# Edge-count blocks of the GNN megakernel: narrower destination windows, smaller one-hot sets, two count tiles and a new block schedule

A Trainium2 kernel in raw Bass, reviewed for correctness before it was run.

## The reference

~~~python
import numpy as np
import jax
import jax.numpy as jnp
def _softmax(x, axis=-1):
    return jax.nn.softmax(x, axis=axis)
def _gelu(x):
    return jax.nn.gelu(x, approximate=True)
def _silu(x):
    return jax.nn.silu(x)
def _sigmoid(x):
    return jax.nn.sigmoid(x)
def _layernorm(x, axis=-1, eps=1e-05):
    m = jnp.mean(x, axis=axis, keepdims=True)
    v = jnp.var(x, axis=axis, keepdims=True)
    return (x - m) / jnp.sqrt(v + eps)
def _scatter_add(tgt, idx, src, axis=0):
    return tgt.at[idx].add(src)
def _segment_sum(src, seg, n):
    return jax.ops.segment_sum(src, seg, n)
kernel_name = 'mk_gnn_ffn_d1_gnn_r8_36dc0c'
def setup_inputs(seed: int=0):
    np.random.seed(seed)
    _w = jnp.asarray
    def _rec_inputs():
        import jax
        import jax.numpy as jnp
        _gk = jax.random.key(seed)
        x = -0.0002117 + 1 * jax.random.normal(jax.random.fold_in(_gk, 1), (1250, 1024), jnp.float32)
        src = jax.random.randint(jax.random.fold_in(_gk, 2), (40000,), 0, 1250, jnp.int32)
        dst = jnp.minimum((1250 * jax.random.uniform(jax.random.fold_in(_gk, 3), (40000,)) ** 2.0).astype(jnp.int32), 9999)
        _o = jnp.argsort(dst, stable=True)
        src = src[_o]
        dst = dst[_o]
        return (x, src, dst)
    x, src, dst = _rec_inputs()
    def _L0_gnn_setup():
        import jax, jax.numpy as jnp
        import numpy as np
        N_NODES = 3125
        N_EDGES = 50000
        D = 1024
        def _sage_layer(h, edge_src, edge_dst, deg_inv, W_self, W_neigh, b):
            msg = h[edge_src]
            agg = jax.ops.segment_sum(msg, edge_dst, num_segments=h.shape[0])
            mean = agg * deg_inv[:, None]
            return h @ W_self + mean @ W_neigh + b
        key = jax.random.key(seed)
        ks = jax.random.split(key, 8)
        s = 1.0 / np.sqrt(D)
        return {'x': jax.random.normal(ks[0], (N_NODES, D), dtype=jnp.float32), 'edge_src': jax.random.randint(ks[1], (N_EDGES,), 0, N_NODES, dtype=jnp.int32), 'edge_dst': jax.random.randint(ks[2], (N_EDGES,), 0, N_NODES, dtype=jnp.int32), 'W_self0': jax.random.normal(ks[3], (D, D), dtype=jnp.float32) * s, 'W_neigh0': jax.random.normal(ks[4], (D, D), dtype=jnp.float32) * s, 'b0': jnp.zeros((D,), dtype=jnp.float32), 'W_self1': jax.random.normal(ks[5], (D, D), dtype=jnp.float32) * s, 'W_neigh1': jax.random.normal(ks[6], (D, D), dtype=jnp.float32) * s, 'b1': jnp.zeros((D,), dtype=jnp.float32)}
    _L0_gnn_all = _L0_gnn_setup()
    _L0_gnn_in = {k: v for k, v in _L0_gnn_all.items() if k in ('W_self0', 'W_neigh0', 'b0', 'W_self1', 'W_neigh1', 'b1')}
    del _L0_gnn_all
    def _L0_ffn_setup():
        import jax, jax.numpy as jnp
        import numpy as np
        import math
        BETA = 0.9
        THRESHOLD = 1.0
        NUM_STEPS = 5
        ALPHA = 2.0
        @jax.custom_vjp
        def spike_fn(u):
            return (u > 0).astype(u.dtype)
        def _spike_fwd(u):
            return (spike_fn(u), u)
        def _spike_bwd(u, g):
            s = jnp.pi / 2.0 * ALPHA * u
            return (g * (ALPHA / 2.0) / (1.0 + s * s),)
        spike_fn.defvjp(_spike_fwd, _spike_bwd)
        key = jax.random.key(seed)
        k1, k2, k3 = jax.random.split(key, 3)
        n_embd = 1024
        x = jax.random.normal(k1, (4, 256, n_embd), dtype=jnp.float32)
        W_fc = jax.random.normal(k2, (4 * n_embd, n_embd), dtype=jnp.float32) / math.sqrt(n_embd)
        W_proj = jax.random.normal(k3, (n_embd, 4 * n_embd), dtype=jnp.float32) / math.sqrt(4 * n_embd)
        return {'x': x, 'W_fc': W_fc, 'W_proj': W_proj}
    _L0_ffn_all = _L0_ffn_setup()
    _L0_ffn_in = {k: v for k, v in _L0_ffn_all.items() if k in ('W_fc', 'W_proj')}
    del _L0_ffn_all
    return {'x': x, 'src': src, 'dst': dst, 'L0_gnn_W_self0': _L0_gnn_in['W_self0'], 'L0_gnn_W_neigh0': _L0_gnn_in['W_neigh0'], 'L0_gnn_b0': _L0_gnn_in['b0'], 'L0_gnn_W_self1': _L0_gnn_in['W_self1'], 'L0_gnn_W_neigh1': _L0_gnn_in['W_neigh1'], 'L0_gnn_b1': _L0_gnn_in['b1'], 'L0_ffn_W_fc': _L0_ffn_in['W_fc'], 'L0_ffn_W_proj': _L0_ffn_in['W_proj']}
def reference(x, src, dst, L0_gnn_W_self0, L0_gnn_W_neigh0, L0_gnn_b0, L0_gnn_W_self1, L0_gnn_W_neigh1, L0_gnn_b1, L0_ffn_W_fc, L0_ffn_W_proj):
    import jax
    import jax.numpy as jnp
    def _L0_gnn_ref(x, edge_src, edge_dst, W_self0, W_neigh0, b0, W_self1, W_neigh1, b1):
        import jax, jax.numpy as jnp
        import numpy as np
        N_NODES = 3125
        N_EDGES = 50000
        D = 1024
        def _sage_layer(h, edge_src, edge_dst, deg_inv, W_self, W_neigh, b):
            msg = h[edge_src]
            agg = jax.ops.segment_sum(msg, edge_dst, num_segments=h.shape[0])
            mean = agg * deg_inv[:, None]
            return h @ W_self + mean @ W_neigh + b
        N = x.shape[0]
        deg = jax.ops.segment_sum(jnp.ones_like(edge_dst, dtype=x.dtype), edge_dst, num_segments=N)
        deg_inv = 1.0 / jnp.maximum(deg, 1.0)
        h = jax.nn.relu(_sage_layer(x, edge_src, edge_dst, deg_inv, W_self0, W_neigh0, b0))
        out = _sage_layer(h, edge_src, edge_dst, deg_inv, W_self1, W_neigh1, b1)
        return out
    def _L0_ffn_ref(x, W_fc, W_proj):
        import jax, jax.numpy as jnp
        import numpy as np
        import math
        BETA = 0.9
        THRESHOLD = 1.0
        NUM_STEPS = 5
        ALPHA = 2.0
        @jax.custom_vjp
        def spike_fn(u):
            return (u > 0).astype(u.dtype)
        def _spike_fwd(u):
            return (spike_fn(u), u)
        def _spike_bwd(u, g):
            s = jnp.pi / 2.0 * ALPHA * u
            return (g * (ALPHA / 2.0) / (1.0 + s * s),)
        spike_fn.defvjp(_spike_fwd, _spike_bwd)
        h = jnp.square(jax.nn.relu(jnp.einsum('bsd,fd->bsf', x, W_fc)))
        y = jnp.einsum('bsf,df->bsd', h, W_proj)
        def step(mem, _):
            reset = jax.lax.stop_gradient(spike_fn(mem - THRESHOLD))
            mem_new = BETA * mem + y - reset * THRESHOLD
            spk = spike_fn(mem_new - THRESHOLD)
            return (mem_new, spk)
        mem0 = jnp.zeros_like(y)
        _, spks = jax.lax.scan(step, mem0, None, length=NUM_STEPS)
        return jnp.sum(spks, axis=0) / NUM_STEPS
    x = x + _L0_gnn_ref(_layernorm(x, axis=-1), src, dst, L0_gnn_W_self0, L0_gnn_W_neigh0, L0_gnn_b0, L0_gnn_W_self1, L0_gnn_W_neigh1, L0_gnn_b1)
    x = x + _L0_ffn_ref(_layernorm(x, axis=-1)[None], L0_ffn_W_fc, L0_ffn_W_proj)[0]
    return x
_drawn_inputs = setup_inputs
def setup_inputs(seed=0):
    import zlib
    import numpy as np
    out = dict(_drawn_inputs(seed))
    spreads = {'L0_gnn_b0': (0.0, 0.1), 'L0_gnn_b1': (0.0, 0.1)}
    factors = {}
    for name, (base, spread) in spreads.items():
        noise = np.random.default_rng([zlib.crc32(name.encode()), seed]).standard_normal(out[name].shape)
        drawn = base * np.exp(spread * noise) if base else spread * noise
        out[name] = jnp.asarray(drawn.astype(out[name].dtype))
    for name, factor in factors.items():
        out[name] = (out[name] * factor).astype(out[name].dtype)
    return out
~~~

## The kernel before

This version passed the check below.

Parts that the change does not touch are left out, as marked.

~~~python
from contextlib import ExitStack
import concourse.bass as bass
from concourse import mybir
F32 = mybir.dt.float32
F32R = mybir.dt.float32r
BF16 = mybir.dt.bfloat16
F16 = mybir.dt.float16
I32 = mybir.dt.int32
ALU = mybir.AluOpType
ACT = mybir.ActivationFunctionType
AX = mybir.AxisListType
ds = bass.ds
NODES, D, F, EDGES = 1250, 1024, 4096, 40000
P = 125
CHUNKS = EDGES // P
GROUP = 4
GROUPS = CHUNKS // GROUP
T = 128
TILES = (NODES + T - 1) // T
PADDED = TILES * T
LAST_ROWS = NODES - (TILES - 1) * T
KD = D // 128
HALF = 512
WINDOW = 32
SHIFT = 5
WINDOWS = PADDED // WINDOW
WINDOW_COLS = WINDOW * TILES
PER_TILE = T // WINDOW
FIRST_WINDOW = 7 * PER_TILE
COUNT_TILES = 1
SET = 3
HEAD_SET, LOOP_SETS = 0, (1, 2)
ACT_SET = 2
LOOP_CHUNKS = SET * len(LOOP_SETS)
PAD_CHUNKS = 8
NO_KEY = -1.0e6
HI, LO = 0, 1
EPS = 1e-5
LN_STEPS = 9
SAFE_GROUPS = 8.0
assert SAFE_GROUPS * GROUP * P <= 4095
STEPS, BETA, THRESHOLD = 5, 0.9, 1.0
F_TILE = 128
F_TILES = F // F_TILE
BLOCK = 4
BLOCKS = F_TILES // BLOCK
TURN_AT = 7
GROUPS_OF_TILES = ((0, 6, ((0, 384), (384, 384))), (6, 4, ((0, 3 * T + LAST_ROWS),)))
Y_START = 16
ADDED = (2 * GROUPS_OF_TILES[0][1] * BLOCKS, 2 * GROUPS_OF_TILES[1][1] * (BLOCKS - 1))
LIF_STEPS = 3 * (STEPS - 1) + 2
SPIKE_SLOTS = 13
MEM_STEPS = 2 * (STEPS - 1)
BOUND_ROW, SPREAD_AT = 2 * GROUPS, 2 * GROUPS + 2 * WINDOWS
A0_STORES = (5, 9)
PASSES = ((HI, HI), (HI, LO), (LO, HI))
A0, S0, G0, A1, S1, G1 = (TILES * stage for stage in range(6))
ORDER = {A0: list(range(TILES)), S0: [8, 9] + list(range(8)), A1: [8, 9] + list(range(8)),
         S1: [6, 7, 8, 9] + list(range(6))}
PHASE = {A0: 0, S0: 1, A1: 2, S1: 3}
BLOCK_SLOTS = {}
for _unit, _ks in [(A0 + 1, (6,))] + [(A0 + n, (3,)) for n in range(2, TILES)] + [(S0 + p, (0, 2, 4, 6)) for p in range(1, 8)] + [(S0 + 8, (0, 2, 4))]:
    for _k in _ks:
        BLOCK_SLOTS.setdefault(_unit, []).append((_k, sum(map(len, BLOCK_SLOTS.values()))))
assert sum(map(len, BLOCK_SLOTS.values())) == WINDOWS
def window_of(i):
    return (i + FIRST_WINDOW) % WINDOWS
def tile_of(i):
    return window_of(i) // PER_TILE
def blocks_of(unit):
    return [i for _, i in BLOCK_SLOTS.get(unit, [])]
def rows_of(n):
    return LAST_ROWS if n == TILES - 1 else T
def gnn_ffn(nc, x, dst_cols, src_cols, dst_rows, w_self0, w_neigh0, b0, w_self1, w_neigh1, b1,
            w_fc, w_proj, out):
    with ExitStack() as ctx:
        def sem(name):
            return ctx.enter_context(nc.semaphore(name))
        at_dram = nc.dram_tensor("at_dram", (TILES, T, TILES, T), F32, kind="Internal").ap()
        part_dram = [nc.dram_tensor(f"part{l}_dram", (TILES, T, D), F32, kind="Internal").ap() for l in range(2)]
        xt_dram = [nc.dram_tensor(f"xt{l}_dram", (TILES, 128, 2, KD, T), F32, kind="Internal").ap()
                   for l in range(2)]
        x2_dram = nc.dram_tensor("x2_dram", (128, KD, 2, GROUPS_OF_TILES[1][1] * T), F32, kind="Internal").ap()
        x1_dram = nc.dram_tensor("x1_dram", (PADDED, D), F32, kind="Internal").ap()
        cursor = [(nc.sbuf_base + 63) // 64 * 64]
        def at_address(address, name, shape, dt):
            return nc.alloc_sbuf_tensor_at(name, shape, dt, offset=address)
        def nbytes(shape, dt):
            n = 2 if dt in (BF16, F16) else 4
            for s in shape[1:]:
                n *= s
            return (n + 31) // 32 * 32
        def put(name, shape, dt):
            a = cursor[0]
            cursor[0] += nbytes(shape, dt)
            assert cursor[0] <= nc.sbuf_usable_end, (name, cursor[0], nc.sbuf_usable_end)
            return at_address(a, name, shape, dt)
        def put_from(address, *what):
            made = []
            cursor[0] = address
            for name, shape, dt in what:
                made.append(put(name, shape, dt))
            return made
        ident = put("ident", [128, 128], F32)
        ident_narrow = put("ident_narrow", [128, 128], BF16)
        at_sum = put("at_sum", [128, T], F32)
        dinv = put("dinv", [T, TILES], F32)
        ones_col = put("ones_col", [128, 1], F32)
        many = put("many", [1, 2], F32)
        many_int = put("many_int", [1, 2], I32)
        window_range = put("window_range", [1, 2 * WINDOWS], I32)
        eps_col = put("eps_col", [T, 1], F32)
        stats = put("stats", [T, 2, 2, 6], F32)
        mean_var = put("mean_var", [T, 2, 2], F32)
        std = put("std", [T, 2], F32)
        rstd = put("rstd", [T, 2], F32)
        newton = put("newton", [T, 2], F32)
        base = cursor[0]
        z = put("z", [128, TILES, 2, D], F32R)
        z_end = cursor[0]
        w = put("w", [128, KD, 2, D], F32R)
        w_end = cursor[0]
        w_landing = at_address(z_end, "w_landing", [128, KD, 2, D], F32)
        w_raw = put("w_raw", [128, 2, D], F32)
        xt_at = cursor[0]
        xt = [put(f"xt{j}", [128, 2, KD, T], F32R) for j in range(2)]
        rows = [put(f"rows{j}", [T, D], F32) for j in range(4)]
        rows_end = cursor[0]
        bias = put("bias", [T, D], F32)
        at_at = cursor[0]
        at = put_from(at_at, *((f"at{j}", [128, TILES, T], F32R) for j in range(2)))
        at_end = cursor[0]
        at_raw = [tile[:, :, :].bitcast(F32) for tile in at]
        counts_tile, edge_col, iota, zero_w, current, src_hot, key_hot, dist = put_from(
            at_at, ("counts_tile", [128, COUNT_TILES, TILES, T], F32),
            ("edge_col", [P, 2, CHUNKS + PAD_CHUNKS], F32), ("iota", [128, WINDOW_COLS], F16), ("zero_w", [P, T], F16),
            ("current", [P, 2, SET], F32), ("src_hot", [P, 3, SET, 128], BF16),
            ("key_hot", [P, 3, SET, WINDOW_COLS], BF16), ("dist", [P, SET, 128], BF16))
        (edge_int, tmp_int, key_part, dst_int, dst_rows_f, chunk_min, chunk_max, group_min, group_max, window_first,
         window_next, from_end, from_start, below, above, may_hold, bounds, bound_col, range_f, min_diag, ones_square,
         held_from, held, ones_narrow) = put_from(
            base + 7 * nbytes([128, 2, D], F32R),
            ("edge_int", [P, 2, CHUNKS], I32), ("tmp_int", [P, 3, CHUNKS], I32), ("key_part", [P, CHUNKS], F32),
            ("dst_int", [GROUPS, GROUP, P], I32), ("dst_rows_f", [GROUPS, GROUP, P], F32),
            ("chunk_min", [GROUPS, GROUP], F32), ("chunk_max", [GROUPS, GROUP], F32),
            ("group_min", [GROUPS, 1], F32), ("group_max", [GROUPS, 1], F32),
            ("window_first", [GROUPS, WINDOWS, GROUP], F32), ("window_next", [GROUPS, WINDOWS, GROUP], F32),
            ("from_end", [GROUPS, WINDOWS, GROUP], F32), ("from_start", [GROUPS, WINDOWS, GROUP], F32),
            ("below", [GROUPS, WINDOWS, GROUP], F32), ("above", [GROUPS, WINDOWS, GROUP], F32),
            ("may_hold", [GROUPS, WINDOWS, GROUP], F32), ("bounds", [GROUPS, 2, WINDOWS], F32),
            ("bound_col", [WINDOWS, 2], F32), ("range_f", [1, 2, WINDOWS], F32),
            ("min_diag", [GROUPS, GROUPS], F32), ("ones_square", [GROUPS, GROUPS], F32),
            ("held_from", [GROUPS, GROUPS], BF16), ("held", [GROUPS, GROUPS], BF16), ("ones_narrow", [GROUPS, 1], BF16))
        assert cursor[0] <= z_end
        n0, n1 = (count * T for _, count, _ in GROUPS_OF_TILES)
        pr_w, hid, y0 = put_from(base, ("pr_w", [128, BLOCK, 2, D], F32R), ("hid", [128, BLOCK, 2, n0], F32R),
                                 ("y0", [T, n0 // T, D], F32))
        assert cursor[0] <= z_end
        hid_at = base + nbytes([128, BLOCK, 2, D], F32R)
        y0_at = hid_at + nbytes([128, BLOCK, 2, n0], F32R)
        x2t0, fc_w = put_from(z_end, ("x2t0", [128, KD, 2, n0], F32R), ("fc_w", [128, 2, KD, 2, F_TILE], F32R))
        assert cursor[0] <= w_end
        (fc_raw,) = put_from(w_end, ("fc_raw", [128, 2, KD, F_TILE], F32))
        assert cursor[0] <= xt_at
        (x2t1,) = put_from(xt_at, ("x2t1", [128, KD, 2, n1], F32R))
        assert cursor[0] <= rows_end
        (lif_a,) = put_from(rows_end, ("lif_a", [T, D], F32))
        pr_raw, relu, square = put_from(at_at, ("pr_raw", [128, 2, D], F32), ("relu", [128, 2, HALF], F32),
                                        ("square", [128, 2, HALF], F32))
        y1, x1_0, lif_b = put_from(z_end, ("y1", [T, n1 // T, D], F32), ("x1_0", [T, n0 // T, D], F32),
                                   ("lif_b", [T, D], F32))
        assert cursor[0] <= z_end + nbytes([128, KD, 2, n0], F32R)
        hid1, lif_c = put_from(hid_at, ("hid1", [128, BLOCK, 2, n1], F32R), ("lif_c", [T, D], F32))
        assert cursor[0] <= y0_at
        x1_1, sign, spikes = put_from(xt_at, ("x1_1", [T, n1 // T, D], F32), ("sign", [T, 2, HALF], BF16),
                                      ("spikes", [T, SPIKE_SLOTS, HALF], BF16))
        assert cursor[0] <= rows_end
        hid1_more, pr_w4 = put_from(y0_at, ("hid1_more", [128, BLOCK, 2, n1], F32R), ("pr_w4", [128, 2, D], F32R))
        assert cursor[0] <= z_end
        x1_0_at = z_end + nbytes([T, n1 // T, D], F32)
        pr_w_more = [pr_w4] + put_from(x1_0_at, *((f"pr_w{j}", [128, 2, D], F32R) for j in range(BLOCK + 1, 2 * BLOCK)))
        assert cursor[0] <= x1_0_at + nbytes([T, n0 // T, D], F32)
        def hid_of(g, j):
            return (hid, hid1)[g][:, j, :, :] if j < BLOCK else hid1_more[:, j - BLOCK, :, :]
        def pr_of(j):
            return pr_w[:, j, :, :] if j < BLOCK else pr_w_more[j - BLOCK][:, :, :]
        x2t, y = (x2t0, x2t1), (y0, y1)
        bank = ctx.enter_context(nc.psum_tensor("bank", [128, 8, HALF], F32))
        constants = sem("constants")
        rows_in = sem("rows_in")
        edges_in = sem("edges_in")
        edge_steps = sem("edge_steps")
        edge_cols_ready = sem("edge_cols_ready")
        bounds_turned = sem("bounds_turned")
        range_ready = sem("range_ready")
        min_spread = sem("min_spread")
        held_ready = sem("held_ready")
        held_summed = sem("held_summed")
        many_steps = sem("many_steps")
        many_ready = sem("many_ready")
        table_loaded = sem("table_loaded")
        current_ready = sem("current_ready")
        current_seen = sem("current_seen")
        src_hot_ready = sem("src_hot_ready")
        dist_ready = sem("dist_ready")
        act_hot_ready = sem("act_hot_ready")
        key_hot_ready = [sem(f"key_hot_ready{s}") for s in range(3)]
        hot_used = [sem(f"hot_used{s}") for s in range(3)]
        counts_summed = sem("counts_summed")
        counts_copied = sem("counts_copied")
        at_stored = sem("at_stored")
        w_in = [sem(f"w_in{k}") for k in range(KD)]
        w_high = sem("w_high")
        w_low = sem("w_low")
        w_low_pool = sem("w_low_pool")
        w_used = sem("w_used")
        x_in = [sem(f"x_in{j}") for j in range(2)]
        ln_steps = sem("ln_steps")
        ln_std = sem("ln_std")
        row_ready = sem("row_ready")
        row_turned = sem("row_turned")
        row_high = sem("row_high")
        row_low = sem("row_low")
        xt_in = [sem(f"xt_in{j}") for j in range(2)]
        xt_stored = [sem(f"xt_stored{j}") for j in range(2)]
        pair_done = sem("pair_done")
        pair_taken = sem("pair_taken")
        z_high = sem("z_high")
        z_low = sem("z_low")
        bias_in = sem("bias_in")
        res_in = [sem(f"res_in{j}") for j in range(2)]
        part_ready = sem("part_ready")
        part_stored = [sem(f"part_stored{j}") for j in range(2)]
        part_in = [sem(f"part_in{j}") for j in range(2)]
        at_in = [sem(f"at_in{j}") for j in range(2)]
        at_sum_ready = sem("at_sum_ready")
        deg_done = sem("deg_done")
        deg_steps = sem("deg_steps")
        x1_ready = sem("x1_ready")
        x1_stored = [sem(f"x1_stored{j}") for j in range(2)]
        x2_stored = [sem(f"x2_stored{j}") for j in range(2)]
        x2_in_last = sem("x2_in_last")
        fc_in = [sem(f"fc_in{q}") for q in range(2)]
        fc_high = sem("fc_high")
        fc_low = sem("fc_low")
        pr_in = [sem(f"pr_in{q}") for q in range(2)]
        pr_high = sem("pr_high")
        pr_low = sem("pr_low")
        hid_summed = sem("hid_summed")
        hid_relu = sem("hid_relu")
        hid_square = sem("hid_square")
        hid_high = sem("hid_high")
        hid_low = sem("hid_low")
        proj_summed = sem("proj_summed")
        y_added = sem("y_added")
        y_zero = sem("y_zero")
        x1_in = [sem(f"x1_in{g}") for g in range(2)]
        lif_steps = sem("lif_steps")
        mem_steps = sem("mem_steps")
        signs = sem("signs")
        spikes_ready = sem("spikes_ready")
        spikes_counted = sem("spikes_counted")
        result_ready = sem("result_ready")
        out_stored = [sem(f"out_stored{g}") for g in range(2)]
        LAST_HALVES = 2 * n1 // T
        MEM_STAGES = [[(half - late, step + late * MEM_STEPS // 2) for step in range(MEM_STEPS // 2) for late in (0, 1)
                       if 0 <= half - late < LAST_HALVES] for half in range(LAST_HALVES + 1)]
        MEM_ORDER = [entry for stage in MEM_STAGES for entry in stage]
        SPIKE_STAGES = [[(half, 0)] * (half < LAST_HALVES) + [(h, (step + 1) // 2) for h, step in stage if step % 2 == 1]
                        for half, stage in enumerate(MEM_STAGES)]
        SPIKE_ORDER = [entry for stage in SPIKE_STAGES for entry in stage]
# ... lines 272 to 277 left out
        POOL_LOW = (5, 6)
# ... lines 279 to 286 left out
        def wait_taken(engine, u):
            if A0 <= u < G0:
                engine.wait_ge(pair_taken, u + 1)
            elif G0 <= u < A1:
# ... lines 291 to 299 left out
        def load_ranges(engine, registers, w):
            engine.load(registers, window_range[0:1, ds(2 * w, 4)])
            values = [bass.RuntimeValue.of_register_unchecked(register, min_val=SET + end, max_val=CHUNKS + 2 + end)
                      for register, end in zip(registers, (0, 1, 0, 1))]
            return values[0:2], values[2:4]
        block = ctx.enter_context(nc.Block())
        @block.sync
        def _(sp):
            w_dram = [v.rearrange("(k p) n -> k p n", p=128) for v in (w_neigh0, w_self0, w_neigh1, w_self1)]
            EDGE_PARTS = ((0, 112), (112, P))
            def x_rows(n):
                return x[n * T:n * T + rows_of(n), :]
            def load_w(phase, k):
                if phase > 0:
# ... lines 314 to 317 left out
                    else:
                        sp.wait_ge(pair_done, 2 * ((A0, S0, A1)[phase - 1] + TILES))
                sp.dma_start(raw_w(k), w_dram[phase][k]).then_inc(w_in[k], 16)
            def load_x(n):
# ... lines 322 to 329 left out
            def load_xt(stage, p):
                n, j = ORDER[stage][p], p % 2
                sp.wait_ge(pair_done, 2 * (stage + p - 1))
                sp.wait_ge(xt_stored[n % 2], stored_xts(0 if stage == S0 else 1, n))
                if n % 2 != j or stage != S0:
                    sp.wait_ge(xt_stored[j], stored_xts(1, 8 + j))
                sp.dma_start(xt[j][:, :, :, :].bitcast(F32), xt_dram[0 if stage == S0 else 1][n]).then_inc(xt_in[j], 16)
            def store_counts(t):
                sp.wait_ge(counts_copied, PER_TILE * (t + 1))
                sp.dma_start(at_dram[tile_of(PER_TILE * t)], counts_tile[:, t % COUNT_TILES, :, :]).then_inc(at_stored, 16)
            def store_part(stage, p):
                if stage == S0:
                    wait_taken(sp, S0 + p)
                else:
                    sp.wait_ge(part_ready, p + 1)
# ... lines 345 to 371 left out
            for n in range(TILES):
# ... lines 373 to 378 left out
                if n < TILES - 2:
                    store_xt(0, n)
                if n in A0_STORES:
                    store_counts(A0_STORES.index(n))
            for k in range(2, KD):
                load_w(1, k)
            for p in range(TILES):
                if p + 1 < TILES and p >= 1:
                    load_xt(S0, p + 1)
                if p >= 1:
                    store_part(S0, p - 1)
                for i in blocks_of(S0 + p):
                    if i % PER_TILE == PER_TILE - 1 and i // PER_TILE >= len(A0_STORES):
                        store_counts(i // PER_TILE)
            load_w(2, 0)
            load_w(2, 1)
            sp.wait_ge(at_stored, 16 * TILES)
            for j in range(2):
                sp.dma_start(at_raw[j][:, :, :], at_dram[j]).then_inc(at_in[j], 16)
            store_part(S0, TILES - 1)
            load_part(0, 0)
            load_part(0, 1)
# ... lines 401 to 411 left out
            store_xt(1, TILES - 1)
            wait_taken(sp, S0 + TILES - 1)
            load_bias(b1)
            load_xt(A1, 2)
# ... lines 416 to 491 left out
        def _(pool):
            nc.gpsimd.memset(ident[:, :], 0.0).then_inc(constants, 1)
            for first, base_value in ((window_first, 0), (window_next, WINDOW)):
                nc.gpsimd.iota(first[:, :, :], pattern=[[WINDOW, WINDOWS], [0, GROUP]], base=base_value,
                               channel_multiplier=0, allow_small_or_imprecise_dtypes=True).then_inc(constants, 1)
            pool.wait_ge(constants, 1)
# ... lines 498 to 515 left out
            def head_of_block(i, first, end):
                pool.wait_ge(hot_used[HEAD_SET], i + 1)
                nc.gpsimd.tensor_copy(current[:, :, :], edge_col[:, :, ds(first - SET, SET)]).then_inc(current_ready, 1)
                pool.wait_ge(current_ready, i + 1)
                pool.sem_inc(current_seen, 1)
                for c in range(SET):
                    ins = nc.gpsimd.tensor_scalar(src_hot[:, HEAD_SET, c, :], iota[0:P, 0:128], current[:, 0, c:c + 1],
                                                  None, ALU.is_equal)
# ... lines 524 to 556 left out
        def _(act):
# ... lines 558 to 562 left out
            def high_of_row(l, n, func):
                j = n % 2
                if l == 0 and n >= 2:
                    act.wait_ge(pair_done, 2 * (A0 + n - 1))
                    act.wait_ge(xt_stored[j], 16 * (n // 2))
                elif l == 1 and n < 2:
                    act.wait_ge(pair_done, 2 * (S0 + TILES - 2 + n + 1))
                elif l == 1:
                    act.wait_ge(xt_stored[j], 16 * (TILES // 2 - 1 + n // 2))
# ... lines 572 to 594 left out
            def src_one_hots(i):
# ... lines 596 to 598 left out
                with act.Fori(first, end, LOOP_CHUNKS) as g:
                    act.wait_ge(act_hot_ready, visit)
                    for c in range(SET):
                        chunk = g + (SET * LOOP_SETS.index(ACT_SET) + c)
                        ins = nc.scalar.activation(dist[:, c, :], iota[0:P, 0:128], ACT.Square,
                                                   bias=edge_col[:, 0, ds(chunk, 1)], scale=-1.0)
# ... lines 605 to 610 left out
            def copy_counts(i):
                t = i // PER_TILE
                if i % PER_TILE == 0 and t >= COUNT_TILES:
                    act.wait_ge(at_stored, 16 * (t - COUNT_TILES + 1))
                act.wait_ge(counts_summed, i + 1)
                c = i % PER_TILE * WINDOW
                nc.scalar.activation(counts_tile[:, t % COUNT_TILES, :, c:c + WINDOW],
                                     bank[:, 4 + i % 2, 0:WINDOW_COLS].rearrange("p (a m) -> p a m", a=TILES),
                                     ACT.Copy).then_inc(counts_copied, 1)
# ... lines 620 to 637 left out
            for n in range(1, TILES):
                blocks = blocks_of(A0 + n)
                high_of_z(A0, n - 1)
                if n + 1 < TILES:
                    high_of_row(0, n + 1, ACT.Copy)
# ... lines 643 to 650 left out
            for k in range(4):
                high_of_w(1, k)
            high_of_z(A0, TILES - 1)
            for k in range(4, KD):
                high_of_w(1, k)
            act.sem_inc(hid_relu, 2)
            for p in range(TILES):
                for i in blocks_of(S0 + p):
                    src_one_hots(i)
                    copy_counts(i)
# ... lines 661 to 744 left out
        def _(dve):
# ... lines 746 to 775 left out
            def keys_and_ranges():
                dve.wait_ge(edges_in, 64)
                nc.vector.tensor_scalar(tmp_int[:, 0, :], edge_int[:, 0, :], 7, None, ALU.logical_shift_right).then_inc(edge_steps, 1)
                nc.vector.tensor_scalar(tmp_int[:, 1, :], edge_int[:, 0, :], 127, None, ALU.bitwise_and).then_inc(edge_steps, 1)
                nc.vector.tensor_scalar(tmp_int[:, 2, :], edge_int[:, 1, :], SHIFT, None,
                                        ALU.logical_shift_right).then_inc(edge_steps, 1)
                dve.wait_ge(edge_steps, 16)
                dve.wait_ge(constants, 10)
                nc.vector.tensor_copy(edge_col[:, 0, 0:CHUNKS], tmp_int[:, 1, :]).then_inc(edge_cols_ready, 1)
                nc.vector.scalar_tensor_tensor(out=key_part[:, :], in0=tmp_int[:, 0, :], scalar=float(WINDOW),
                                               in1=edge_int[:, 1, :], op0=ALU.mult, op1=ALU.add).then_inc(edge_steps, 1)
                dve.wait_ge(bounds_turned, 4)
                ends = bank[0:1, 5, BOUND_ROW:BOUND_ROW + 2 * WINDOWS].rearrange("p (e w) -> p e w", e=2)
                nc.vector.tensor_scalar(range_f[:, 0, :], ends[:, 0, :], -1.0, float(CHUNKS + SET),
                                        ALU.mult, ALU.add).then_inc(edge_steps, 1)
                dve.wait_ge(edge_steps, 18)
                nc.vector.tensor_scalar(range_f[:, 0, :], range_f[:, 0, :], float(CHUNKS + SET - 1), None,
                                        ALU.min).then_inc(edge_steps, 1)
                nc.vector.scalar_tensor_tensor(out=edge_col[:, 1, 0:CHUNKS], in0=tmp_int[:, 2, :],
                                               scalar=float(WINDOW_COLS - WINDOW), in1=key_part[:, :],
                                               op0=ALU.mult, op1=ALU.add).then_inc(edge_cols_ready, 1)
                dve.wait_ge(edge_steps, 19)
# ... lines 798 to 819 left out
            def key_one_hots(i, v, first, end):
                dve.wait_ge(current_ready, i + 1)
                for c in range(SET):
                    ins = nc.vector.tensor_scalar(key_hot[:, HEAD_SET, c, :], iota[0:P, :], float(v * WINDOW_COLS),
                                                  current[:, 1, c:c + 1], ALU.add, ALU.is_equal)
                ins.then_inc(key_hot_ready[HEAD_SET], 1)
                with dve.Fori(first, end, LOOP_CHUNKS) as g:
                    for place, s in enumerate(LOOP_SETS):
                        dve.wait_ge(hot_used[s], visit)
                        for c in range(SET):
                            chunk = g + (SET * place + c)
                            if s != ACT_SET:
                                nc.vector.tensor_scalar(src_hot[:, s, c, :], iota[0:P, 0:128],
# ... lines 833 to 907 left out
            for n in range(1, TILES):
                blocks = blocks_of(A0 + n)
                low_of_z(A0, n - 1)
                if n + 1 < TILES:
                    low_of_row(0, n + 1)
# ... lines 913 to 918 left out
            for k in range(4):
                low_of_w(1, k)
            low_of_z(A0, TILES - 1)
            for k in range(4, KD):
                low_of_w(1, k)
            def take_self(stage, p):
# ... lines 925 to 927 left out
                if p == 0:
                    dve.wait_ge(bias_in, 16 * (1 if stage == S0 else 2))
                if p >= 2:
                    dve.wait_ge(part_stored[j], 16 * ((TILES // 2 if stage == S1 else 0) + p // 2))
# ... lines 932 to 962 left out
            for p in range(TILES):
                blocks = blocks_of(S0 + p)
                if p >= 1:
                    take_self(S0, p - 1)
                for i in blocks[1 if p else 0:]:
                    block_of_edges(i)
                for i in blocks_of(S0 + p + 1)[0:1]:
                    block_of_edges(i)
            sum_at(0)
            take_self(S0, TILES - 1)
            for n in range(TILES):
                if n >= 1:
# ... lines 975 to 1123 left out
        def _(pe):
# ... lines 1125 to 1132 left out
            def products_of_set(i, s, use, start=False):
# ... lines 1134 to 1137 left out
                pe.wait_ge(key_hot_ready[s], use)
                for c in range(SET):
                    ins = nc.tensor.matmul(bank[:, 4 + i % 2, 0:WINDOW_COLS], src_hot[:, s, c, :], key_hot[:, s, c, :],
                                           start=(start and c == 0), stop=False)
# ... lines 1142 to 1167 left out
            def dense(stage, p, between=None):
                u, phase, n = stage + p, PHASE[stage], ORDER[stage][p]
                j = p % 2
                if stage == A0:
                    pe.wait_ge(row_low, 2 * turned(0, n) + 2)
                elif p < 2:
# ... lines 1174 to 1216 left out
            turn_row(0, 0)
            dense(A0, 0, {1: turn_bounds, 3: spread_bounds, 6: lambda: turn_row(0, 1)})
            for n in range(1, TILES):
                between = {k: (lambda i=i: block_of_edges(i)) for k, i in BLOCK_SLOTS.get(A0 + n, [])}
                if n + 1 < TILES:
                    between[4 if n == 1 else 1] = lambda: turn_row(0, n + 1)
                if n == 1:
                    between[3] = sum_held
                if n == 2:
                    pe.wait_ge(many_ready, 2)
                    many_edges = pe.value_load(many_int[0:1, 0:1], min_val=0, max_val=1)
                    few_edges = pe.value_load(many_int[0:1, 1:2], min_val=0, max_val=1)
                dense(A0, n, between)
            for p in range(TILES):
                dense(S0, p, {k: (lambda i=i: block_of_edges(i)) for k, i in BLOCK_SLOTS.get(S0 + p, [])})
            def degree(n):
                pe.wait_ge(at_sum_ready, n + 1)
# ... lines 1234 to 1340 left out
def kernel(x, src, dst, L0_gnn_W_self0, L0_gnn_W_neigh0, L0_gnn_b0, L0_gnn_W_self1, L0_gnn_W_neigh1, L0_gnn_b1,
# ... lines 1342 to 1359 left out
    args = {name: nc.dram_tensor(name, a.shape, mybir.dt.from_np(a.dtype), kind="ExternalInput").ap()
            for name, a in arrays.items()}
    args["out"] = nc.dram_tensor("out", (NODES, D), F32, kind="ExternalOutput").ap()
# ... lines 1363 to 1366 left out
~~~

## The change

The change halves the destination window from 32 to 16 nodes, giving 80 windows of 160 count columns. Each one-hot set shrinks from three edge chunks to two, so less padding work is done per window. The SBUF freed by the smaller one-hots pays for a second count tile, so copying one tile's counts can overlap the store of the previous tile. The 80 blocks are spread again over the slots of the two dense stages, and the early stores move to match.

~~~diff
--- before.py
+++ after.py
@@ -20,16 +20,16 @@
 PADDED = TILES * T
 LAST_ROWS = NODES - (TILES - 1) * T
 KD = D // 128
 HALF = 512
-WINDOW = 32
-SHIFT = 5
+WINDOW = 16
+SHIFT = 4
 WINDOWS = PADDED // WINDOW
 WINDOW_COLS = WINDOW * TILES
 PER_TILE = T // WINDOW
 FIRST_WINDOW = 7 * PER_TILE
-COUNT_TILES = 1
-SET = 3
+COUNT_TILES = 2
+SET = 2
 HEAD_SET, LOOP_SETS = 0, (1, 2)
 ACT_SET = 2
 LOOP_CHUNKS = SET * len(LOOP_SETS)
 PAD_CHUNKS = 8
@@ -51,16 +51,18 @@
 LIF_STEPS = 3 * (STEPS - 1) + 2
 SPIKE_SLOTS = 13
 MEM_STEPS = 2 * (STEPS - 1)
 BOUND_ROW, SPREAD_AT = 2 * GROUPS, 2 * GROUPS + 2 * WINDOWS
-A0_STORES = (5, 9)
+A0_STORES = (6, 8)
 PASSES = ((HI, HI), (HI, LO), (LO, HI))
 A0, S0, G0, A1, S1, G1 = (TILES * stage for stage in range(6))
 ORDER = {A0: list(range(TILES)), S0: [8, 9] + list(range(8)), A1: [8, 9] + list(range(8)),
          S1: [6, 7, 8, 9] + list(range(6))}
 PHASE = {A0: 0, S0: 1, A1: 2, S1: 3}
 BLOCK_SLOTS = {}
-for _unit, _ks in [(A0 + 1, (6,))] + [(A0 + n, (3,)) for n in range(2, TILES)] + [(S0 + p, (0, 2, 4, 6)) for p in range(1, 8)] + [(S0 + 8, (0, 2, 4))]:
+for _unit, _ks in (
+        [(A0 + 1, (6,))] + [(A0 + n, (2, 4, 6)) for n in range(2, TILES - 1)] + [(A0 + 9, (2,)), (S0, (5, 6, 7))]
+        + [(S0 + p, range(7)) for p in range(1, 7)] + [(S0 + p, range(6)) for p in (7, 8)]):
     for _k in _ks:
         BLOCK_SLOTS.setdefault(_unit, []).append((_k, sum(map(len, BLOCK_SLOTS.values()))))
 assert sum(map(len, BLOCK_SLOTS.values())) == WINDOWS
 def window_of(i):
~~~

## The check

The check is the build for the chip, then a run in the instruction-level simulator with its race detector on. The run must end, and the outputs must be finite and agree with the reference within bounds. The ways it can end:

A. it passes
B. a data race: two accesses to the same memory (SBUF, PSUM or DRAM) that nothing orders, a PSUM bank conflict among them
C. a semaphore race: a wait that different increments can meet, or an increment or clear that is not ordered with a wait and can change what the wait sees
D. deadlock or hang: instructions wait on each other for ever, whether the build finds the cycle, the simulator stops, or the run times out
E. NaN or inf turns up in an output or on the way
F. wrong values: finite, but they differ from the reference by more than the check allows
G. a read of memory that was never written or still holds another tile's data, or an access out of bounds
H. the build refuses the kernel: no space, an operand or instruction that the hardware rules do not allow, or a check of the builder such as low-precision accumulation
I. the chip stops the program with an error

## The review, before the run

**Block schedule.** The slots give 1 + 21 + 1 + 3 + 42 + 12 = 80 = `WINDOWS`, so the assert holds. No A0 slot collides with `turn_row` (1, or 4 in unit 1) or `sum_held` (3 in unit 1). Slot 7 at S0 is new and needs `dense` to call `between` for all eight k. That loop is hidden, but `KD` is 8.

**SBUF.** The count and one-hot group falls from 17504 to 17440 bytes per partition. `window_range` grows by 320, so the end moves up 256 bytes to about 212288 above the base. The room is about 208 KiB, so it should fit. The scratch tables come to 23104 bytes against the 24576 of three z slots, so that assert holds.

**PSUM.** `BOUND_ROW` is 160 and `SPREAD_AT` is 320; a spread of `GROUPS` columns ends at 400, below 512. Block 1 now enters bank 5 at unit 2 slot 2, after `pe.wait_ge(many_ready, 2)`.

**Ranges.** Window 79 covers nodes 1264 to 1279 and is always empty. The clamp `CHUNKS + SET - 1` gives first = 321. The register bounds allow chunk index 325 at most, and `edge_col` has 328 columns.

**Keys.** The key is window·160 + source tile·16 + dst%16, below 12800 and exact in fp32. The fp16 iota stops at 159.

**`at` reload.** Both `at_raw` tiles now lie over the two count tiles. `sp.wait_ge(at_stored, 16 * TILES)` waits for every store, so this is safe.

**Deadlock.** Tile t ends at block 8t+7: units 4 and 6, then S0+0, +1, +2, +4, +5, +6, +7 and +8. Block 16 (unit 7) needs store 0, issued at n = 6. Block 24 (S0+0) needs store 1, issued at n = 8. Block 32 (S0+1) needs store 2, issued at p = 0. The later waits follow the same pattern, and no cycle appears.

**`at_stored`, the place that deserves the least trust.** `copy_counts` guards reuse of a count tile with `act.wait_ge(at_stored, 16 * (t - COUNT_TILES + 1))`. Every store increments this one semaphore.

With `COUNT_TILES = 1`, copying tile t waited for store t−1, so two stores were never in flight together. Each threshold could be met in one way only.

With `COUNT_TILES = 2`, `store_counts(t+1)` waits only for `counts_copied`. The copies of tile t+1 required only store t−1 to be complete. Nothing orders completion of store t before issue of store t+1, for instance with t = 2.

Concrete case: block 32 starts tile 4 in slot 0 and waits for `at_stored` ≥ 48, meaning stores 0, 1 and 2. Store 3 is issued once `counts_copied` reaches 32, which block 31's copy provides just before that wait. SP's other waits at p = 1 concern earlier work. Starting from 32, either store 2 or store 3 can bring the semaphore to 48. If store 3 does so, ACT overwrites slot 0 while store 2 may still be reading it.

Issuing both from SP does not close this. The Trainium skill's "DMA: Bandwidth & Descriptors" says completion is not FIFO per issuing engine, and asks for one semaphore per in-flight slot. Elsewhere in the kernel these semaphores follow that: `xt_stored[j]`, `part_stored[j]`, `x_in[j]`, `at_in[j]` and `w_in[k]`. `at_stored` was not split when its buffer became double.

In practice the stores are microseconds apart, so values would probably be right. A detector that reasons from ordering should still object. The main doubt is whether it treats DMAs of one queue as ordered; if so, the version passes.

**Numerics.** The counts are sums of exact 0/1 products in fp32 PSUM and do not depend on window width.

Chances: A 37%, B 6%, C 46%, D 4%, E 1%, F 1%, G 1%, H 4%, I 0%.

Forecast: C.

## The result

The version failed with a semaphore race.

~~~text
SemaphoreRace: Activation (I-1384) waits for semaphore $126 at_stored >= 16, which can be met by SP (I-184) (incremented it to 16) and also by SP (I-190) (incremented it to 32): on hardware the wait may pass after either.
~~~

## The repair

A later version passed the same check. Against the failing version:

~~~diff
--- before.py
+++ after.py
@@ -204,19 +204,19 @@
         current_ready = sem("current_ready")
         current_seen = sem("current_seen")
         src_hot_ready = sem("src_hot_ready")
         dist_ready = sem("dist_ready")
         act_hot_ready = sem("act_hot_ready")
         key_hot_ready = [sem(f"key_hot_ready{s}") for s in range(3)]
         hot_used = [sem(f"hot_used{s}") for s in range(3)]
         counts_summed = sem("counts_summed")
         counts_copied = sem("counts_copied")
-        at_stored = sem("at_stored")
+        at_stored = [sem(f"at_stored{j}") for j in range(COUNT_TILES)]
         w_in = [sem(f"w_in{k}") for k in range(KD)]
         w_high = sem("w_high")
         w_low = sem("w_low")
         w_low_pool = sem("w_low_pool")
         w_used = sem("w_used")
         x_in = [sem(f"x_in{j}") for j in range(2)]
         ln_steps = sem("ln_steps")
         ln_std = sem("ln_std")
         row_ready = sem("row_ready")
@@ -332,19 +332,19 @@
             def load_xt(stage, p):
                 n, j = ORDER[stage][p], p % 2
                 sp.wait_ge(pair_done, 2 * (stage + p - 1))
                 sp.wait_ge(xt_stored[n % 2], stored_xts(0 if stage == S0 else 1, n))
                 if n % 2 != j or stage != S0:
                     sp.wait_ge(xt_stored[j], stored_xts(1, 8 + j))
                 sp.dma_start(xt[j][:, :, :, :].bitcast(F32), xt_dram[0 if stage == S0 else 1][n]).then_inc(xt_in[j], 16)
             def store_counts(t):
                 sp.wait_ge(counts_copied, PER_TILE * (t + 1))
-                sp.dma_start(at_dram[tile_of(PER_TILE * t)], counts_tile[:, t % COUNT_TILES, :, :]).then_inc(at_stored, 16)
+                sp.dma_start(at_dram[tile_of(PER_TILE * t)], counts_tile[:, t % COUNT_TILES, :, :]).then_inc(at_stored[t % COUNT_TILES], 16)
             def store_part(stage, p):
                 if stage == S0:
                     wait_taken(sp, S0 + p)
                 else:
                     sp.wait_ge(part_ready, p + 1)
                 sp.dma_start(part_dram[stage == S1][ORDER[stage][p]], rows[p % 2][:, :]).then_inc(part_stored[p % 2], 16)
             def load_part(l, n):
                 j = n % 2
                 if n < 2:
@@ -388,19 +388,20 @@
                 if p + 1 < TILES and p >= 1:
                     load_xt(S0, p + 1)
                 if p >= 1:
                     store_part(S0, p - 1)
                 for i in blocks_of(S0 + p):
                     if i % PER_TILE == PER_TILE - 1 and i // PER_TILE >= len(A0_STORES):
                         store_counts(i // PER_TILE)
             load_w(2, 0)
             load_w(2, 1)
-            sp.wait_ge(at_stored, 16 * TILES)
+            for j in range(COUNT_TILES):
+                sp.wait_ge(at_stored[j], 16 * (TILES // COUNT_TILES))
             for j in range(2):
                 sp.dma_start(at_raw[j][:, :, :], at_dram[j]).then_inc(at_in[j], 16)
             store_part(S0, TILES - 1)
             load_part(0, 0)
             load_part(0, 1)
             for n in range(TILES):
                 if n >= 1 and n + 1 < TILES:
                     load_at(G0, n + 1)
                 if 2 <= n < KD:
@@ -607,19 +608,19 @@
                     ins.then_inc(dist_ready, 1)
                     act.wait_ge(dist_ready, visit)
                     act.wait_ge(hot_used[ACT_SET], visit)
                     nc.scalar.activation(src_hot[:, ACT_SET, :, :], dist[:, :, :], ACT.Relu, bias=1.0,
                                          scale=-1.0).then_inc(act_hot_ready, 1)
                     act.reg_add(visit, visit, 1)
             def copy_counts(i):
                 t = i // PER_TILE
                 if i % PER_TILE == 0 and t >= COUNT_TILES:
-                    act.wait_ge(at_stored, 16 * (t - COUNT_TILES + 1))
+                    act.wait_ge(at_stored[t % COUNT_TILES], 16 * (t // COUNT_TILES))
                 act.wait_ge(counts_summed, i + 1)
                 c = i % PER_TILE * WINDOW
                 nc.scalar.activation(counts_tile[:, t % COUNT_TILES, :, c:c + WINDOW],
                                      bank[:, 4 + i % 2, 0:WINDOW_COLS].rearrange("p (a m) -> p a m", a=TILES),
                                      ACT.Copy).then_inc(counts_copied, 1)
             act.wait_ge(constants, 7)
             nc.scalar.activation(std[:, 0:1], eps_col[:, :], ACT.Sqrt).then_inc(table_loaded, 1)
             act.wait_ge(table_loaded, 1)
             standard_deviation(0, 0)
~~~

## Why

**What the message names.** The only Activation wait on `at_stored` in the shown code is in `copy_counts`: `act.wait_ge(at_stored, 16 * (t - COUNT_TILES + 1))`. With `COUNT_TILES = 2` it first runs at t = 2, and only there is its threshold 16. `PER_TILE` is 128 / 16 = 8, so t = 2 begins at block 16. The slot counts are 1 in unit 1 and 3 in each of units 2 to 8, so blocks 13 to 15 lie in unit 6 and block 16 is the first of unit 7.

SP issues `store_counts(0)` at n = 6 and `store_counts(1)` at n = 8, from `A0_STORES = (6, 8)`. Counted in that order they raise `at_stored` to 16 and then 32, which fits I-184 and I-190. The message prints no line numbers, so this mapping rests on the values.

**Why the second store can meet the wait.**
- Block 16 writes tile 2 into slot 0, so it needs store 0 to be complete.
- Store 1 is gated by `sp.wait_ge(counts_copied, PER_TILE * (t + 1))`, that is 16.
- `counts_copied` reaches 16 with the copy of block 15, which ACT issues before it waits for block 16.
- SP can therefore issue store 1 while ACT still waits, and nothing makes SP wait for store 0 first.

Both stores add 16 to one semaphore. If some of store 1's increments land before the last of store 0's, the wait can pass while store 0 may still be reading slot 0.

The pattern repeats at later tiles. The wait for tile t means stores 0 to t−2, while store t−1 may be in flight as well. The tool printed only the first case.

**Why the earlier version was clean.** With `COUNT_TILES = 1` the wait at tile t was 16·t, meaning stores 0 to t−1. Store t needed copies of tile t, and those come after that wait in ACT's order. Two stores were never open together.

**The repair.** Four places work together, and none of the changed lines is unrelated.
- `at_stored = [sem(f"at_stored{j}") for j in range(COUNT_TILES)]` gives each slot its own semaphore.
- `.then_inc(at_stored[t % COUNT_TILES], 16)` counts each store on the slot it reads.
- `act.wait_ge(at_stored[t % COUNT_TILES], 16 * (t // COUNT_TILES))` waits for the earlier stores of that slot only. For t = 2 it asks slot 0 for 16, which store 0 alone can supply. Store 2 is the next on that semaphore and needs `counts_copied` at 24, hence copies issued after this wait. For t = 9 it asks slot 1 for 64, which stores 1, 3, 5 and 7 supply.
- The final SP wait becomes `16 * (TILES // COUNT_TILES)` = 80 on each semaphore, five stores each. The old final wait for 160 was not ambiguous, because it needed all ten stores; it changes only because the semaphore is now a list.

This cures the fault and does not merely silence the check. At most one store per semaphore is in flight, so each threshold can be reached by one store only. The two-slot overlap remains, and the repaired version passed.

**Not settled.** No run shows whether the failing version would have given wrong values. Whether the checker would also have reported the later tiles is not run.

## On a chip

It could do harm on a chip: if early completions of store 1 fill the count, ACT overwrites slot 0 while store 0 is still reading it, and wrong edge counts reach `at_dram`. This rests on the code and on the Trainium skill's "DMA: Bandwidth & Descriptors", which says DMAs from one issuing engine need not complete in order and reports stale data on trn2 from two in-flight DMAs sharing a semaphore. How often it would happen in this kernel is not shown; SP issues the two stores two iterations of its loop apart.

## The review in hindsight

The forecast C was right, and so was the cause. The deciding step was the comparison of `COUNT_TILES` 1 and 2: "Nothing orders completion of store t before issue of store t+1", joined with the fact that `at_stored` was not split when its buffer became double. The remedy it pointed to, one semaphore per in-flight slot, is the repair.

One real flaw is that it worked out block 32 and missed block 16, the case the tool reported. In its deadlock paragraph it wrote "Block 16 (unit 7) needs store 0, issued at n = 6" and "Block 24 (S0+0) needs store 1, issued at n = 8", but did not ask whether store 1 could already be issued while block 16 waited. `PER_TILE * (t + 1)` is 16 for store 1, and block 15's copy supplies that just before block 16's wait. The rule it had stated in general covers this trip too.

It also left its main doubt open, whether the detector treats DMAs of one queue as ordered, and gave A 37%. The page it cited says the chip does not order their completions, and the kernel's own split semaphores such as `part_stored[j]` fit that, though neither states the detector's rule.

## What to carry to other kernels

When a buffer goes from one slot to two, look at the semaphore that releases it: a single counter that was sound with one DMA in flight can become ambiguous once two can be. For each wait, list every increment that can be issued before the wait passes; if more of them exist than the threshold needs and nothing orders the extra ones after the counted ones, give each slot its own semaphore, recompute the thresholds per slot, and make the same list again for each new wait. Issuing the DMAs from one engine does not help such a shared counter, because early completions of the later DMA can fill the count. Start with the first trip that reuses a slot, since that is where the checker reported it here.
